# A change to a kernel

A Trainium2 kernel in raw Bass. Each change is traced through the code before it is run; then its result is given, and at the end why.

## The inputs

From the reference program:

~~~python
kernel_name = 'mk_prb_d1_jaxref_r8_b86ce2'
_drawn_inputs = setup_inputs
def setup_inputs(seed: int=0):
    np.random.seed(seed)
    _w = jnp.asarray
    def _L0_attn_setup():
        import jax, jax.numpy as jnp
        import numpy as np
        LN_EPS = 1e-05
        DENOM_EPS = 1e-06
        NUM_HEADS = 16
        def _layer_norm(x, gamma, beta):
            mu = jnp.mean(x, axis=-1, keepdims=True)
            var = jnp.mean(jnp.square(x - mu), axis=-1, keepdims=True)
            return (x - mu) * jax.lax.rsqrt(var + LN_EPS) * gamma + beta
        key = jax.random.key(seed)
        k1, k2, k3 = jax.random.split(key, 3)
        B, L, D = (4, 512, 128)
        x = jax.random.normal(k1, (B, L, D), dtype=jnp.float32)
        gamma = jnp.ones((D,), dtype=jnp.float32)
        beta = jnp.zeros((D,), dtype=jnp.float32)
        Wqkv = jax.random.normal(k2, (D, 3 * D), dtype=jnp.float32) / np.sqrt(D)
        Wout = jax.random.normal(k3, (D, D), dtype=jnp.float32) / np.sqrt(D)
        return {'x': x, 'gamma': gamma, 'beta': beta, 'Wqkv': Wqkv, 'Wout': Wout}
    _L0_attn_in = _L0_attn_setup()
    def _L0_ffn_setup():
        import jax, jax.numpy as jnp
        import numpy as np
        B, C, D = (2, 256, 128)
        I = 256
        E, K = (8, 2)
        CF = 1.25
        key = jax.random.key(seed)
        k1, k2, k3, k4 = jax.random.split(key, 4)
        scale = 0.02
        return {'hidden_states': jax.random.normal(k1, (B, C, D), jnp.float32), 'Wg': jax.random.normal(k2, (E, D), jnp.float32) * scale, 'W1': jax.random.normal(k3, (E, D, 2 * I), jnp.float32) * scale, 'W2': jax.random.normal(k4, (E, I, D), jnp.float32) * scale}
    _L0_ffn_in = _L0_ffn_setup()
    _d = {'L0_attn_x': _L0_attn_in['x'], 'L0_attn_gamma': _L0_attn_in['gamma'], 'L0_attn_beta': _L0_attn_in['beta'], 'L0_attn_Wqkv': _L0_attn_in['Wqkv'], 'L0_attn_Wout': _L0_attn_in['Wout'], 'L0_ffn_Wg': _L0_ffn_in['Wg'], 'L0_ffn_W1': _L0_ffn_in['W1'], 'L0_ffn_W2': _L0_ffn_in['W2']}
    _x0 = _d['L0_attn_x']
    _d['L0_attn_x'] = jax.random.normal(jax.random.fold_in(jax.random.key(seed), 1), (2, 1024, 128), dtype=_x0.dtype)
    del _x0
    return _d
def setup_inputs(seed=0):
    import zlib
    import numpy as np
    out = dict(_drawn_inputs(seed))
    spreads = {'L0_attn_gamma': (1.0, 0.6), 'L0_attn_beta': (0.0, 0.492)}
    factors = {'L0_ffn_Wg': 8.0, 'L0_ffn_W1': 8.0, 'L0_ffn_W2': 8.0}
    for name, (base, spread) in spreads.items():
        noise = np.random.default_rng([zlib.crc32(name.encode()), seed]).standard_normal(out[name].shape)
        drawn = base * np.exp(spread * noise) if base else spread * noise
        out[name] = jnp.asarray(drawn.astype(out[name].dtype))
    for name, factor in factors.items():
        out[name] = (out[name] * factor).astype(out[name].dtype)
    return out
~~~

## The kernel

This version passes the check below. Parts that the changes do not touch are left out, as marked.

~~~python
from contextlib import ExitStack
import concourse.bass as bass
from concourse import mybir
F32 = mybir.dt.float32
F32R = mybir.dt.float32r
F16 = mybir.dt.float16
BF16 = mybir.dt.bfloat16
I32 = mybir.dt.int32
ALU = mybir.AluOpType
ACT = mybir.ActivationFunctionType
AX = mybir.AxisListType
P = 128
LN_EPS = 1e-5
DENOM_EPS = 1e-6
HEADS = 16
TOP_K = 2
CAPACITY_FACTOR = 1.25
GROUP = 4
DENSE = 1
# ... lines 20 to 26 stand in the diff
DROPPED = 16384.0
PARTS = ((0, 3), (3, 2))
TOKEN, RANKS, GATES, ROW = 128, 129, 131, 136
def moe_attention_block(nc, x, gamma, beta, wqkv, wout, wg_t, w1, w2, out):
    B, L, D = x.shape
    N = B * L
    E, _, F2 = w1.shape
    F = F2 // 2
    T = N // P
    G = T // GROUP
    TB = L // P
    CAP = int(N * TOP_K * CAPACITY_FACTOR / E)
    ST = CAP // P
    R = E - DENSE
    RT = R * ST
    HD = D // HEADS
    FC = F // P
# ... lines 44 to 53 stand in the diff
    pieces = [[("queries", g)] for g in range(G)]
    for u in range(U + 2):
# ... lines 56 to 58 left out
    spots = [(s, c, i) for s in range(S) for c in range(FC) for i in range(2)]
# ... lines 60 to 62 left out
    sum_tiles, sums_with = [], {}
    def note_sum(name, tiles):
        sum_tiles.append(tiles)
        sums_with[name] = len(sum_tiles)
    for i in range(EARLY):
        for j in range(GROUP):
            note_sum(("early", i), (all_token_steps[i][1] + j,))
    for s in range(S):
        for c in range(FC):
            for i in range(2):
                for kind, u in pieces_at.get((s, c, i), []):
                    if kind == "projection":
                        note_sum((kind, u), (2 * u, 2 * u + 1))
# ... lines 76 to 92 stand in the diff
        def sem(name):
            return ctx.enter_context(nc.semaphore(name))
        xs = sb("xs", [P, T, D])
        acc = xs
        xa = sb("xa", [P, T, ROW])
        xn = xa[:, :, 0:D]
        xT_hi = sb("xT_hi", [P, N], F32R)
# ... lines 100 to 104 left out
        wqkv_sb = sb("wqkv_sb", [P, QKV])
# ... lines 106 to 108 left out
        wg_sb = sb("wg_sb", [P, E])
        gamma_sb = sb("gamma_sb", [P, 1])
        beta_sb = sb("beta_sb", [P, 1])
        bias = sb("bias", [P, QKV])
        ident = sb("ident", [P, P])
        earlier = sb("earlier", [P, P], BF16)
        ones_bf = sb("ones_bf", [P, P], BF16)
        head_block = sb("head_block", [P, D])
# ... lines 117 to 123 stand in the diff
        unused = sb("unused", [P, 1])
        stats = sb("stats", [P, T, 6])
# ... lines 126 to 132 left out
        rest = sb("rest", [P, T, E])
        eq = sb("eq", [P, T, E])
        chosen = sb("chosen", [P, TOP_K, T, E])
        top = [sb(f"top{k}", [P, T]) for k in range(TOP_K)]
        gap = sb("gap", [P, T])
        gap_exp = sb("gap_exp", [P, T])
        gate_sum = sb("gate_sum", [P, T])
        gate0 = sb("gate0", [P, T])
        assigned = sb("assigned", [P, T, E], BF16)
        kept = sb("kept", [P, T])
        slot_all = sb("slot_all", [P, T, E])
        drop = sb("drop", [P, T, E])
        picked = sb("picked", [P, TOP_K, T, E])
        slot = sb("slot", [P, TOP_K, T])
        slot_i = sb("slot_i", [P, TOP_K, T], I32)
        no_slot = sb("no_slot", [P, TOP_K, T])
        gate_dense = sb("gate_dense", [P, T])
# ... lines 150 to 155 stand in the diff
        y_early = sb("y_early", [P, EARLY, GROUP * P])
        gelu = [sb(f"gelu{i}", [P, GROUP * P]) for i in range(2)]
        hid = [sb(f"hid{i}", [P, FC, GROUP * P]) for i in range(2)]
        pre = sb("pre", [P, T, 2 * D])
        wqkv_g, beta_cols = (pre[:, 0:2, :].rearrange("p t n -> p (t n)")[:, a:b] for a, b in ((0, QKV), (QKV, QKV + P)))
        xT = pre[:, T // 2:T, :].rearrange("p t n -> p (t n)")
        val = sb("val", [P, T, D + 2])
        expo = sb("expo", [P, T, 2 * D])
        qT = sb("qT", [P, N])
        state = [sb(f"state{b}", [P, KVW]) for b in range(B)]
        den = sb("den", [P, 2, HEADS])
        den_inv = sb("den_inv", [P, 2, HEADS])
        att = [sb(f"att{i}", [P, 2, D]) for i in range(2)]
# ... lines 169 to 178 stand in the diff
        w2_in = [sem(f"w2_in{i}") for i in range(2)]
        vacant_stored = sem("vacant_stored")
# ... lines 181 to 188 stand in the diff
        zeros_ready = sem("zeros_ready")
        const_ready = sem("const_ready")
# ... lines 191 to 197 left out
        xn_act_ready = sem("xn_act_ready")
# ... lines 199 to 202 left out
        xT_ready = sem("xT_ready")
        wsmall_ready = sem("wsmall_ready")
        logits_ready = sem("logits_ready")
# ... lines 206 to 209 left out
        gap_ready = sem("gap_ready")
        gap_exp_ready = sem("gap_exp_ready")
# ... lines 212 to 217 stand in the diff
        var2_ready = sem("var2_ready")
        std2_ready = sem("std2_ready")
# ... lines 220 to 237 left out
        early_y = sem("early_y")
        xg_raw = sem("xg_raw")
# ... lines 240 to 245 stand in the diff
        down_done = sem("down_done")
        y_evac = sem("y_evac")
        acc_added = sem("acc_added")
        block = ctx.enter_context(nc.Block())
        @block.sync
        def _(sp):
            for g in range(G):
                sp.dma_start(xs[:, g * GROUP:(g + 1) * GROUP, :],
                             x_tiles[:, g * GROUP:(g + 1) * GROUP, :]).then_inc(x_in[g], 16)
            def load_w1(i):
                sp.dma_start(w1_raw[:, 2 * i:2 * i + 2, :],
                             w1[2 * i:2 * i + 2].rearrange("e p n -> p e n")).then_inc(w1_in[i], 16)
# ... lines 258 to 284 stand in the diff
        @block.gpsimd
        def _(pool):
            count = [0]
            def link(ins):
                count[0] += 1
                ins.then_inc(pool_step, 1)
                pool.wait_ge(pool_step, count[0])
            link(nc.gpsimd.memset(ident[:], 0.0))
# ... lines 293 to 303 stand in the diff
                                    base=0, pattern=[[1, P]], channel_multiplier=-1)
            nc.gpsimd.memset(ones_bf[:], 1.0)
            nc.gpsimd.iota(rank[:], pattern=[[0, T], [-1, E]], base=E, channel_multiplier=0,
                           allow_small_or_imprecise_dtypes=True)
            nc.gpsimd.iota(no_slot[:], pattern=[[N, TOP_K], [P, T]], base=R * CAP, channel_multiplier=1,
                           allow_small_or_imprecise_dtypes=True)
            link(nc.gpsimd.memset(first_slot[:], DROPPED))
            nc.gpsimd.iota(first_slot[:, :, DENSE:E], pattern=[[0, T], [CAP, R]], base=0,
                           channel_multiplier=0, allow_small_or_imprecise_dtypes=True).then_inc(const_ready, 1)
            link(nc.gpsimd.memset(head_cols[:], 1.0))
            link(nc.gpsimd.affine_select(out=head_cols[:], in_=head_cols[:], compare_op=ALU.is_ge, fill=0.0,
                                         base=0, pattern=[[-HD, HEADS]], channel_multiplier=1))
            link(nc.gpsimd.affine_select(out=head_cols[:], in_=head_cols[:], compare_op=ALU.is_ge, fill=0.0,
                                         base=HD - 1, pattern=[[HD, HEADS]], channel_multiplier=-1))
            nc.gpsimd.tensor_copy(head_block[:, :].rearrange("p (h c) -> p h c", h=HEADS),
                                  head_cols[:, :].unsqueeze(2).broadcast_to((P, HEADS, HD))).then_inc(const_ready, 1)
            pool.wait_ge(w1_hi_ready, 1)
            nc.gpsimd.tensor_tensor(w1_lo[:, 0, :], w1_raw[:, 0, :], w1_hi[:, 0, :].bitcast(F32),
                                    ALU.subtract).then_inc(w1_first_ready, 1)
            pool.wait_ge(xT_hi_ready, 1)
# ... lines 324 to 348 stand in the diff
            act.dma_start(wg_sb[:, :], wg_t).then_inc(small_in, 16)
            act.dma_start(gamma_sb[:, :], gamma).then_inc(small_in, 16)
            act.dma_start(beta_sb[:, :], beta).then_inc(small_in, 16)
            act.dma_start(wout_sb[:, :], wout).then_inc(small_in, 16)
            def root(g):
                act.wait_ge(mv_ready, g + 1)
                nc.scalar.activation(std1[:, g * GROUP:(g + 1) * GROUP], mv[:, g * GROUP:(g + 1) * GROUP, 1],
                                     ACT.Sqrt, bias=eps[:, 0:1]).then_inc(std1_ready, 1)
            def normalise(g):
                act.wait_ge(nmi_ready, g + 1)
                for t in range(g * GROUP + 2, (g + 1) * GROUP):
                    ins = nc.scalar.activation(xn[:, t, :], xs[:, t, :], ACT.Identity, scale=inv1[:, t:t + 1],
                                               bias=nmi[:, t:t + 1])
                ins.then_inc(xn_act_ready, 1)
            def transposed(g):
                act.wait_ge(xT_raw, g + 1)
                nc.scalar.activation(xT[:, g * 512:(g + 1) * 512], bank_x[g % 2][:, :],
                                     ACT.Copy).then_inc(xT_ready, 1)
            def upper_transposed(g):
                act.wait_ge(xT_ready, g + 1)
                nc.scalar.activation(xT_hi[:, g * 512:(g + 1) * 512], xT[:, g * 512:(g + 1) * 512],
                                     ACT.Copy).then_inc(xT_hi_ready, 1)
            def upper_w1(e):
                act.wait_ge(w1_in[e // 2], 16)
                nc.scalar.activation(w1_hi[:, e, :], w1_raw[:, e, :], ACT.Copy).then_inc(w1_hi_ready, 1)
# ... lines 374 to 382 left out
            normalise(2)
# ... lines 384 to 402 stand in the diff
                    if i >= 1:
                        act.wait_ge(early_hid, FC * (i - 1) + c + 1)
                    nc.scalar.activation(gelu[c][:, :], bank_h[2 * c][:, :], ACT.Gelu).then_inc(early_gelu, 1)
            nc.scalar.activation(unused[:, :], eps[:, :], ACT.Exp)
            act.wait_ge(inv2_ready, 1)
            def scaled_values(t):
                nc.scalar.activation(val[:, t, 0:D], bank_h[t % 4][:, 2 * D:QKV], ACT.Copy,
                                     scale=inv2[:, t:t + 1]).then_inc(val_ready, 1)
            def early_evacuate(i):
                act.wait_ge(early_down, i + 1)
                nc.scalar.activation(y_early[:, i, :], bank_x[i][:, :], ACT.Copy).then_inc(early_y, 1)
            early_evacuate(0)
            for u in range(U):
                act.wait_ge(pre_ready, 2 * u + 2)
                nc.scalar.activation(expo[:, 2 * u:2 * u + 2, :], pre[:, 2 * u:2 * u + 2, :], ACT.Exp,
                                     bias=minus_one[:, 0:1]).then_inc(exp_ready, 1)
# ... lines 419 to 477 left out
        def _(dve):
            count = [0]
            def link(ins):
                count[0] += 1
                ins.then_inc(dve_step, 1)
                dve.wait_ge(dve_step, count[0])
# ... lines 484 to 494 left out
            def normalise(g):
# ... lines 496 to 503 left out
                ins.then_inc(xn_ready, 1)
# ... lines 505 to 510 left out
            nc.vector.tensor_copy(beta_cols, beta_sb[:, 0:1].broadcast_to((P, P))).then_inc(wsmall_ready, 1)
# ... lines 512 to 514 left out
            link(nc.vector.tensor_tensor(var2[:, :], mv[:, :, 1], inv1[:, :], ALU.mult))
            nc.vector.tensor_tensor(var2[:, :], var2[:, :], inv1[:, :], ALU.mult).then_inc(var2_ready, 1)
            def first_sum(g):
                dve.wait_ge(xn_ready, g + 1)
# ... lines 519 to 568 stand in the diff
                                        xT_hi[:, g * 512:(g + 1) * 512].bitcast(F32),
                                        ALU.subtract).then_inc(xT_late_ready, 1)
            def lower_w1(e):
                dve.wait_ge(w1_hi_ready, e + 1)
                nc.vector.tensor_tensor(w1_lo[:, e, :], w1_raw[:, e, :], w1_hi[:, e, :].bitcast(F32),
                                        ALU.subtract).then_inc(w1_lo_ready, 1)
            def early_hidden(i):
                for c in range(FC):
# ... lines 577 to 584 stand in the diff
            link(nc.vector.tensor_tensor(gate_part[:, :], chosen[:, 1, :, 0], xa[:, :, GATES + 1], ALU.mult))
            link(nc.vector.tensor_tensor(gate_dense[:, :], gate_dense[:, :], gate_part[:, :], ALU.add))
            link(nc.vector.tensor_tensor(gate_dense[:, :], gate_dense[:, :], kept[:, :], ALU.mult))
            early_hidden(1)
            def queries_keys(t):
                dve.wait_ge(qkv_raw, t + 1)
                nc.vector.scalar_tensor_tensor(pre[:, t, :], bank_h[t % 4][:, 0:2 * D], inv2[:, t:t + 1],
                                               bias[:, 0:2 * D], ALU.mult, ALU.add).then_inc(pre_ready, 1)
# ... lines 593 to 596 left out
            dve.wait_ge(bias_ready, 1)
# ... lines 598 to 604 left out
            def before_sum(tiles):
                if sums[0] == 0:
                    dve.wait_ge(acc_ready, G)
# ... lines 608 to 618 stand in the diff
                    dve.wait_ge(att_raw, u + 1)
                    both = bank_a[:, 0:2 * KVW].rearrange("p (t c) -> p t c", t=2)
                    link(nc.vector.tensor_scalar(den[:, :, :], both[:, :, D:KVW], DENOM_EPS, None, ALU.add))
                    link(nc.vector.reciprocal(den_inv[:, :, :], den[:, :, :]))
                    if u >= 2:
                        dve.wait_ge(attT_raw, u - 1)
                    nc.vector.tensor_tensor(
                        att[u % 2][:, :, :].rearrange("p t (h c) -> p t h c", h=HEADS),
                        both[:, :, 0:D].rearrange("p t (h c) -> p t h c", h=HEADS),
                        den_inv[:, :, :].unsqueeze(3).broadcast_to((P, 2, HEADS, HD)), ALU.mult).then_inc(att_ready, 1)
                elif kind == "projection":
                    dve.wait_ge(proj_raw, u + 1)
                    before_sum((2 * u, 2 * u + 1))
                    nc.vector.tensor_tensor(acc[:, 2 * u:2 * u + 2, :], acc[:, 2 * u:2 * u + 2, :],
                                            bank_x[0][:, 0:2 * D].rearrange("p (t d) -> p t d", t=2),
                                            ALU.add).then_inc(acc_added, 1)
            def add_early(i):
                _, t0, nt, _ = all_token_steps[i]
                dve.wait_ge(early_y, i + 1)
                for j in range(nt):
                    before_sum((t0 + j,))
                    nc.vector.scalar_tensor_tensor(
                        acc[:, t0 + j, :], y_early[:, i, j * D:(j + 1) * D], gate_dense[:, t0 + j:t0 + j + 1],
                        acc[:, t0 + j, :], ALU.mult, ALU.add).then_inc(acc_added, 1)
            def states():
                dve.wait_ge(const_ready, 2)
                dve.wait_ge(kv_added, B)
                for b in range(B):
# ... lines 647 to 649 left out
                    nc.vector.tensor_tensor(state[b][:, 0:D], v_bias[b], head_block[:, :], ALU.mult)
                    nc.vector.tensor_scalar(state[b][:, D:KVW], head_cols[:, :], kv[:, D:D + 1], None,
                                            ALU.mult).then_inc(state_ready, 1)
            def split_rows(s):
                r = steps[s][3]
                cols = steps[s][2] * P
                dve.wait_ge(xg_hi_ready, r + 1)
# ... lines 657 to 662 stand in the diff
                link(nc.vector.scalar_tensor_tensor(
                    gate_pair[:, first:first + ST, :], rows[:, first:first + ST, RANKS:RANKS + TOP_K], float(E - e),
                    rows[:, first:first + ST, GATES:GATES + TOP_K], ALU.is_equal, ALU.mult))
                nc.vector.tensor_reduce(gate_slot[:, first:first + ST], gate_pair[:, first:first + ST, :],
                                        AX.X, ALU.add).then_inc(gate_ready, 1)
            def add_dense(s):
                _, t0, nt, r = steps[s]
                if r is not None:
                    return
                dve.wait_ge(down_done, s + 1)
                for j in range(nt):
                    before_sum((t0 + j,))
                    nc.vector.scalar_tensor_tensor(
                        acc[:, t0 + j, :], bank_y[:, j * D:(j + 1) * D], gate_dense[:, t0 + j:t0 + j + 1],
                        acc[:, t0 + j, :], ALU.mult, ALU.add).then_inc(acc_added, 1)
# ... lines 678 to 680 left out
            for s in range(S):
                cols = steps[s][2] * P
                for c in range(FC):
# ... lines 684 to 689 left out
                    nc.vector.tensor_tensor(hid[s % 2][:, c, 0:cols], gelu[i % 2][:, 0:cols],
                                            bank_h[2 * c + 1][:, 0:cols], ALU.mult).then_inc(hid_ready, 1)
# ... lines 692 to 695 left out
                    if c == 0 and s + 1 < S and steps[s + 1][3] is not None:
# ... lines 697 to 707 stand in the diff
                (a_hi, a_lo), (b_hi, b_lo) = halves
# ... lines 709 to 713 left out
            def transpose_group(g):
                pe.wait_ge(xn_ready, g + 1)
                pe.wait_ge(xn_act_ready, g + 1)
                if g >= 2:
                    pe.wait_ge(xT_ready, g - 1)
                for j in range(GROUP):
                    ins = nc.tensor.transpose(bank_x[g % 2][:, j * P:(j + 1) * P], xn[:, g * GROUP + j, :],
                                              ident[:, :])
# ... lines 722 to 743 stand in the diff
                    pe.wait_ge(xT_first_ready, 1)
                else:
                    pe.wait_ge(xT_late_ready, g)
            def qkv_tile(t):
                wait_halves(t // GROUP)
                if t >= 4:
                    pe.wait_ge(val_ready, t - 3)
                product(bank_h[t % 4][:, 0:QKV], (x_halves(t), (wqkv_hi[:, :], wqkv_lo[:, :]))).then_inc(qkv_raw, 1)
            def early_products(i):
                e, t0, _, _ = all_token_steps[i]
                pe.wait_ge(w1_first_ready, 1)
                wait_halves(t0 // GROUP)
                right = xT_hi[:, t0 * P:(t0 + GROUP) * P], xT_lo[:, t0 * P:(t0 + GROUP) * P]
                for c in range(FC):
# ... lines 758 to 763 stand in the diff
                    ins.then_inc(early_up, 1)
            def early_results(i):
                e = all_token_steps[i][0]
                pe.wait_ge(early_hid, FC * (i + 1))
                pe.wait_ge(w2_in[min(e // 2, 1)], 16)
                for j in range(GROUP):
                    for c in range(FC):
                        ins = nc.tensor.matmul(bank_x[i][:, j * D:(j + 1) * D], hid[i][:, c, j * P:(j + 1) * P],
# ... lines 772 to 786 stand in the diff
            pe.wait_ge(wsmall_ready, 2)
            pe.wait_ge(early_gelu, FC * EARLY)
            pe.wait_ge(early_hid, FC * EARLY)
# ... lines 790 to 796 stand in the diff
                                       start=(t % TB == 0), stop=(t % TB == TB - 1))
                if t % TB == TB - 1:
# ... lines 799 to 804 stand in the diff
                    kv_tile(t - KV_LAG)
            for t in range(T - KV_LAG, T):
                kv_tile(t)
            bank_x0_read = [(early_y, EARLY)]
            def attention_piece(kind, u):
                if kind == "queries":
                    if u >= 1:
                        pe.wait_ge(qT_ready, u)
                    else:
                        pe.wait_ge(early_y, EARLY)
                    for j in range(GROUP):
                        ins = nc.tensor.transpose(bank_x[1][:, j * P:(j + 1) * P], pre[:, u * GROUP + j, 0:D],
                                                  ident[:, :])
                    ins.then_inc(qT_raw, 1)
                elif kind == "numerators":
                    if u == 0:
                        pe.wait_ge(bias_ready, 1)
# ... lines 822 to 927 left out
~~~

## The check

Each version is built for the chip and then run in the instruction-level simulator with its race detector on. The run must end, and the outputs must be finite and agree with the reference within bounds. A version can fail by a data race, a semaphore race, a deadlock, NaN or inf, wrong values, a read of memory that it has not written, or a refusal by the build. The simulator fills memory that was never written with NaN and refuses most reads of bytes that still belong to an earlier tile. The race detector takes semaphore waits and drains, with what follows from them, as order. Queue order serves between TensorE's matmuls and transposes, except in the row-tile case below; on another engine it does not order a compute instruction's write after an earlier compute instruction's read, whatever the distance. It also counts as data races, when nothing orders them, two engines on one PSUM bank and 32-partition quadrant, reads included; two matmuls from different row tiles of one tiling mode into one bank and quadrant; and two Pool instructions in which different Q7 cores both read or both write the same 16 partitions, the cores being counted from each operand's start partition. A wait on an engine's compute instruction covers its earlier compute instructions. Most reads of SBUF or PSUM bytes last written under another tensor's name are refused, padding included.

## Change 1, to the kernel above

~~~diff
--- before.py
+++ after.py
@@ -20,7 +20,9 @@
 EARLY = 2
 KV_LAG = 4
 RESULTS_AT = 2
-PIECE_SPOTS = 6
+PIECE_SPOTS = 8
+HALVES = 2
+FRONT = 1
 W1_IN_QKV = {1: 1, 3: 2, 5: 3}
 W1_IN_STEP = {(0, 0): 4, (0, 1): 5, (1, 0): 6, (1, 1): 7}
 LOW_IN_STEP = {(0, 0): 1, (0, 1): 2, (1, 0): 3, (1, 1): 4, (3, 1): 5, (5, 1): 6, (7, 1): 7}
@@ -44,10 +46,13 @@
     QKV = 3 * D
     KVW = D + HEADS
     assert D == P and CAP % P == 0 and sum(n for _, n in PARTS) == ST and N <= 2048 and FC == 2
-    assert TOKEN == D and DENSE == 1 and R % 2 == 1
+    TH = T // HALVES
+    GH = G // HALVES
+    assert TOKEN == D and DENSE == 1
     routed_steps = [(e, j0, nj) for e in range(DENSE, E) for j0, nj in PARTS]
     all_token_steps = [(e, g * GROUP, GROUP, None) for e in range(DENSE) for g in range(G)]
-    steps = all_token_steps[EARLY:] + [(e, j0, nj, r) for r, (e, j0, nj) in enumerate(routed_steps)]
+    steps = all_token_steps[EARLY:EARLY + FRONT] + [(e, j0, nj, r) for r, (e, j0, nj) in enumerate(routed_steps)] \
+        + all_token_steps[EARLY + FRONT:]
     S = len(steps)
     step_of_routed = [s for s in range(S) if steps[s][3] is not None]
     U = T // 2
@@ -76,17 +81,24 @@
         if s >= 1 and steps[s - 1][3] is None:
             for j in range(GROUP):
                 note_sum(("step", s - 1), (steps[s - 1][1] + j,))
-    for side in (1, 0):
+    if steps[-1][3] is None:
+        for j in range(GROUP):
+            note_sum(("step", S - 1), (steps[-1][1] + j,))
+    for k in range(TOP_K):
         for g in range(G):
-            note_sum(("routed", side, g), tuple(range(g * GROUP, (g + 1) * GROUP)))
+            note_sum(("choice", k, g), tuple(range(g * GROUP, (g + 1) * GROUP)))
+    for g in range(G):
+        note_sum(("last", g), tuple(range(g * GROUP, (g + 1) * GROUP)))
     def earlier_sum(index, tiles):
         return max([i + 1 for i in range(index) if set(sum_tiles[i]) & set(tiles)], default=0)
     x_tiles = x.rearrange("b (t p) d -> p (b t) d", p=P)
     out_tiles = out.rearrange("b (t p) d -> p (b t) d", p=P)
     x_slots = nc.dram_tensor("x_slots", [R * CAP + TOP_K * N, ROW], F32).ap()
     x_slots_tiles = x_slots[0:R * CAP, :].rearrange("(r j p) w -> p r j w", p=P, j=ST)
-    y_sums = [nc.dram_tensor(f"y_sums{i}", [N + CAP, D], F32).ap() for i in range(2)]
-    y_sums_tiles = [y.rearrange("(t p) d -> p t d", p=P) for y in y_sums]
+    y_rows = nc.dram_tensor("y_rows", [TOP_K * N + 2 * CAP, D], F32).ap()
+    y_last = nc.dram_tensor("y_last", [TOP_K * N + 2 * CAP, D], F32).ap()
+    y_rows_tiles = y_rows[0:TOP_K * N, :].rearrange("(t p) d -> p t d", p=P)
+    y_last_tiles = y_last[0:N, :].rearrange("(t p) d -> p t d", p=P)
     with ExitStack() as ctx:
         def sb(name, shape, dt=F32):
             return ctx.enter_context(nc.sbuf_tensor(name, shape, dt))
@@ -117,7 +129,7 @@
         head_cols = sb("head_cols", [P, HEADS])
         first_slot = sb("first_slot", [P, T, E])
         rank = sb("rank", [P, T, E])
-        vacant = sb("vacant", [P, ST, ROW])
+        vacant = sb("vacant", [P, 2, ST, ROW])
         zeros = sb("zeros", [P, D])
         eps = sb("eps", [P, 1])
         minus_one = sb("minus_one", [P, 1])
@@ -150,6 +162,8 @@
         gate_part = sb("gate_part", [P, T])
         gate_pair = sb("gate_pair", [P, RT, TOP_K])
         gate_slot = sb("gate_slot", [P, RT])
+        choice_row = sb("choice_row", [P, RT])
+        target_i = sb("target_i", [P, RT], I32)
         rows = sb("rows", [P, RT, ROW])
         xg_hi = [sb(f"xg_hi{i}", [P, 3 * P], F32R) for i in range(2)]
         xg_lo = [sb(f"xg_lo{i}", [P, 3 * P], F32R) for i in range(2)]
@@ -169,10 +183,13 @@
         v_bias = [att[b][:, 0, :] for b in range(B)]
         attT = [sb(f"attT{i}", [P, 2 * P]) for i in range(2)]
         fetched = expo[:, :, :].rearrange("p (k h) c -> p k (h c)", k=2).rearrange("p k (t d) -> p k t d", d=D)
+        fetched_last = qT[:, :].rearrange("p (t d) -> p t d", d=D)
         bank_x = [ctx.enter_context(nc.psum_tensor(f"bank_x{i}", [P, 512], F32)) for i in range(2)]
         bank_h = [ctx.enter_context(nc.psum_tensor(f"bank_h{i}", [P, 512], F32)) for i in range(4)]
         bank_y = ctx.enter_context(nc.psum_tensor("bank_y", [P, 512], F32))
         bank_a = ctx.enter_context(nc.psum_tensor("bank_a", [P, 512], F32))
+        logit_bank = [bank[:, 384:384 + TH * E].rearrange("p (t e) -> p t e", e=E) for bank in (bank_y, bank_a)]
+        before_bank = [bank[:, 0:TH * E].rearrange("p (t e) -> p t e", e=E) for bank in (bank_h[3], bank_y)]
         x_in = [sem(f"x_in{g}") for g in range(G)]
         small_in = sem("small_in")
         w1_in = [sem(f"w1_in{i}") for i in range(E // 2)]
@@ -181,8 +198,10 @@
         zeros_stored = sem("zeros_stored")
         rows_out = sem("rows_out")
         rows_in = [sem(f"rows_in{e}") for e in range(R)]
-        y_added = [sem(f"y_added{i}") for i in range(2)]
-        fetched_in = [[sem(f"fetched_in{i}_{g}") for g in range(G)] for i in range(2)]
+        y_stored = [sem(f"y_stored{i}") for i in range(2)]
+        y_last_stored = sem("y_last_stored")
+        fetched_in = [[sem(f"fetched_in{k}_{g}") for g in range(G)] for k in range(TOP_K)]
+        last_in = [sem(f"last_in{g}") for g in range(G)]
         out_stored = sem("out_stored")
         ident_ready = sem("ident_ready")
         vacant_ready = sem("vacant_ready")
@@ -212,6 +231,7 @@
         assigned_ready = sem("assigned_ready")
         before_ready = sem("before_ready")
         slots_ready = sem("slots_ready")
+        kept_ready = sem("kept_ready")
         inv2_ready = sem("inv2_ready")
         bias_raw = sem("bias_raw")
         bias_ready = sem("bias_ready")
@@ -240,6 +260,7 @@
         xg_hi_ready = sem("xg_hi_ready")
         xg_lo_ready = sem("xg_lo_ready")
         gate_ready = sem("gate_ready")
+        target_ready = sem("target_ready")
         up_done = sem("up_done")
         gelu_ready = sem("gelu_ready")
         hid_ready = sem("hid_ready")
@@ -258,27 +279,35 @@
             load_w1(0)
             sp.dma_start(w2_sb[:, 0:2, :, :],
                          w2[0:2].rearrange("e (c p) d -> p e c d", p=P)).then_inc(w2_in[0], 16)
-            sp.wait_ge(vacant_ready, 1)
+            sp.wait_ge(vacant_ready, 2)
             for r in range(R):
-                sp.dma_start(x_slots_tiles[:, r, :, :], vacant[:, :, :]).then_inc(vacant_stored, 16)
+                sp.dma_start(x_slots_tiles[:, r, :, :], vacant[:, r % 2, :, :]).then_inc(vacant_stored, 16)
             for i in range(1, E // 2):
                 load_w1(i)
             sp.dma_start(w2_sb[:, 2:E, :, :],
                          w2[2:E].rearrange("e (c p) d -> p e c d", p=P)).then_inc(w2_in[1], 16)
             sp.wait_ge(zeros_ready, 1)
-            for i in range(2):
-                sp.dma_start(y_sums_tiles[i][:, :, :],
-                             zeros[:, :].unsqueeze(1).broadcast_to((P, T + ST, D))).then_inc(zeros_stored, 16)
+            for k in range(TOP_K):
+                sp.dma_start(y_rows_tiles[:, k * T:(k + 1) * T, :],
+                             zeros[:, :].unsqueeze(1).broadcast_to((P, T, D))).then_inc(zeros_stored, 16)
+            sp.dma_start(y_last_tiles[:, :, :],
+                         zeros[:, :].unsqueeze(1).broadcast_to((P, T, D))).then_inc(zeros_stored, 16)
             sp.wait_ge(rows_out, 16 * TOP_K * T)
             for r in range(R):
                 sp.dma_start(rows[:, r * ST:(r + 1) * ST, :], x_slots_tiles[:, r, :, :]).then_inc(rows_in[r], 16)
-            for i in (1, 0):
-                sp.wait_ge(y_added[i], 16 * ST * len(range(i, R, 2)))
+            for i in range(2):
+                sp.wait_ge(y_stored[i], 16 * ST * len(range(i, R - 1, 2)))
+            for k in range(TOP_K):
                 for g in range(G):
-                    sp.dma_start(fetched[:, i, g * GROUP:(g + 1) * GROUP, :],
-                                 y_sums_tiles[i][:, g * GROUP:(g + 1) * GROUP, :]).then_inc(fetched_in[i][g], 16)
+                    sp.dma_start(fetched[:, k, g * GROUP:(g + 1) * GROUP, :],
+                                 y_rows_tiles[:, k * T + g * GROUP:k * T + (g + 1) * GROUP, :]
+                                 ).then_inc(fetched_in[k][g], 16)
+            sp.wait_ge(y_last_stored, 16 * ST)
             for g in range(G):
-                sp.wait_ge(acc_added, sums_with["routed", 0, g])
+                sp.dma_start(fetched_last[:, g * GROUP:(g + 1) * GROUP, :],
+                             y_last_tiles[:, g * GROUP:(g + 1) * GROUP, :]).then_inc(last_in[g], 16)
+            for g in range(G):
+                sp.wait_ge(acc_added, sums_with["last", g])
                 sp.dma_start(out_tiles[:, g * GROUP:(g + 1) * GROUP, :],
                              acc[:, g * GROUP:(g + 1) * GROUP, :]).then_inc(out_stored, 16)
             sp.wait_ge(out_stored, 16 * G)
@@ -293,11 +322,12 @@
             nc.gpsimd.affine_select(out=ident[:], in_=ident[:], compare_op=ALU.not_equal, fill=1.0,
                                     base=0, pattern=[[-1, P]], channel_multiplier=1).then_inc(ident_ready, 1)
             link(nc.gpsimd.memset(vacant[:], 0.0))
-            nc.gpsimd.iota(vacant[:, :, TOKEN:TOKEN + 1].bitcast(I32), pattern=[[P, ST], [0, 1]], base=N,
-                           channel_multiplier=1).then_inc(vacant_ready, 1)
+            for i in range(2):
+                nc.gpsimd.iota(vacant[:, i, :, TOKEN:TOKEN + 1], pattern=[[P, ST], [0, 1]], base=TOP_K * N + i * CAP,
+                               channel_multiplier=1, allow_small_or_imprecise_dtypes=True).then_inc(vacant_ready, 1)
             link(nc.gpsimd.memset(xa[:, :, D:ROW], 0.0))
-            nc.gpsimd.iota(xa[:, :, TOKEN:TOKEN + 1].bitcast(I32), pattern=[[P, T], [0, 1]], base=0,
-                           channel_multiplier=1)
+            nc.gpsimd.iota(xa[:, :, TOKEN:TOKEN + 1], pattern=[[P, T], [0, 1]], base=0,
+                           channel_multiplier=1, allow_small_or_imprecise_dtypes=True)
             nc.gpsimd.memset(zeros[:], 0.0).then_inc(zeros_ready, 1)
             link(nc.gpsimd.memset(earlier[:], 1.0))
             nc.gpsimd.affine_select(out=earlier[:], in_=earlier[:], compare_op=ALU.is_gt, fill=0.0,
@@ -324,25 +354,26 @@
             nc.gpsimd.tensor_tensor(xT_lo[:, 0:512], xT[:, 0:512], xT_hi[:, 0:512].bitcast(F32),
                                     ALU.subtract).then_inc(xT_first_ready, 1)
             pool.wait_ge(vacant_stored, 16 * R)
-            pool.wait_ge(xn_act_ready, G)
-            for k in range(TOP_K):
-                pool.wait_ge(slots_ready, k + 1)
-                for t in range(T):
-                    nc.gpsimd.indirect_dma_start(
-                        x_slots, bass.IndirectOffsetOnAxis(ap=slot_i[:, k, t:t + 1], axis=0), xa[:, t, :], None,
-                    ).then_inc(rows_out, 16)
-            pool.wait_ge(zeros_stored, 16 * 2)
+            for h in range(HALVES):
+                pool.wait_ge(xn_act_ready, (h + 1) * GH)
+                for k in range(TOP_K):
+                    pool.wait_ge(slots_ready, TOP_K * h + k + 1)
+                    for t in range(h * TH, (h + 1) * TH):
+                        nc.gpsimd.indirect_dma_start(
+                            x_slots, bass.IndirectOffsetOnAxis(ap=slot_i[:, k, t:t + 1], axis=0), xa[:, t, :], None,
+                        ).then_inc(rows_out, 16)
+            pool.wait_ge(zeros_stored, 16 * (TOP_K + 1))
             for r in range(R):
-                if r >= 2:
-                    pool.wait_ge(y_added[r % 2], 16 * ST * (r // 2))
+                if 2 <= r < R - 1:
+                    pool.wait_ge(y_stored[r % 2], 16 * ST * (r // 2))
+                pool.wait_ge(target_ready, r + 1)
                 for i, (j0, nj) in enumerate(PARTS):
                     pool.wait_ge(y_evac, len(PARTS) * r + i + 1)
                     for n in range(r * ST + j0, r * ST + j0 + nj):
                         nc.gpsimd.indirect_dma_start(
-                            y_sums[r % 2],
-                            bass.IndirectOffsetOnAxis(ap=rows[:, n, TOKEN:TOKEN + 1].bitcast(I32), axis=0),
-                            rows[:, n, 0:D], None, compute_op=ALU.add,
-                        ).then_inc(y_added[r % 2], 16)
+                            y_rows if r < R - 1 else y_last,
+                            bass.IndirectOffsetOnAxis(ap=target_i[:, n:n + 1], axis=0), rows[:, n, 0:D], None,
+                        ).then_inc(y_stored[r % 2] if r < R - 1 else y_last_stored, 16)
         @block.scalar
         def _(act):
             act.dma_start(wqkv_sb[:, :], wqkv).then_inc(small_in, 16)
@@ -384,19 +415,23 @@
             transposed(1)
             normalise(3)
             transposed(2)
-            upper_w1(0)
             act.wait_ge(var2_ready, 1)
             nc.scalar.activation(std2[:, :], var2[:, :], ACT.Sqrt, bias=eps[:, 0:1]).then_inc(std2_ready, 1)
+            nc.scalar.activation(unused[:, :], eps[:, :], ACT.Exp)
+            transposed(3)
+            upper_w1(0)
             upper_transposed(0)
-            transposed(3)
-            nc.scalar.activation(unused[:, :], eps[:, :], ACT.Exp)
+            def gap_power(h):
+                act.wait_ge(gap_ready, h + 1)
+                nc.scalar.activation(gap_exp[:, h * TH:(h + 1) * TH], gap[:, h * TH:(h + 1) * TH],
+                                     ACT.Exp).then_inc(gap_exp_ready, 1)
+            gap_power(0)
             for g in range(1, G):
                 upper_transposed(g)
+            gap_power(1)
             act.wait_ge(bias_raw, 1)
-            nc.scalar.activation(bias[:, 0:2 * D], bank_a[:, 0:2 * D], ACT.Copy, bias=1.0)
-            nc.scalar.activation(bias[:, 2 * D:QKV], bank_a[:, 2 * D:QKV], ACT.Copy).then_inc(bias_ready, 1)
-            act.wait_ge(gap_ready, 1)
-            nc.scalar.activation(gap_exp[:, :], gap[:, :], ACT.Exp).then_inc(gap_exp_ready, 1)
+            nc.scalar.activation(bias[:, 0:2 * D], bank_x[1][:, 0:2 * D], ACT.Copy, bias=1.0)
+            nc.scalar.activation(bias[:, 2 * D:QKV], bank_x[1][:, 2 * D:QKV], ACT.Copy).then_inc(bias_ready, 1)
             for i in range(EARLY):
                 for c in range(FC):
                     act.wait_ge(early_up, FC * i + c + 1)
@@ -519,50 +554,68 @@
                 dve.wait_ge(xn_act_ready, g + 1)
                 nc.vector.tensor_tensor(acc[:, g * GROUP:(g + 1) * GROUP, :], xs[:, g * GROUP:(g + 1) * GROUP, :],
                                         xn[:, g * GROUP:(g + 1) * GROUP, :], ALU.add).then_inc(acc_ready, 1)
-            for g in range(G - 1):
-                first_sum(g)
+            first_sum(0)
+            first_sum(1)
+            def of_half(ap, h):
+                return ap[:, h * TH:(h + 1) * TH]
+            def over_experts(ap):
+                return ap.unsqueeze(2).broadcast_to((P, TH, E))
+            def choose(h):
+                scores = logits = logit_bank[h]
+                for k in range(TOP_K):
+                    first = of_half(xa, h)[:, :, RANKS + k]
+                    link(nc.vector.tensor_reduce(of_half(top[k], h), scores, AX.X, ALU.max))
+                    if k == 1:
+                        nc.vector.tensor_tensor(of_half(gap, h), of_half(top[1], h), of_half(top[0], h),
+                                                ALU.subtract).then_inc(gap_ready, 1)
+                    link(nc.vector.tensor_tensor(of_half(eq, h), scores, over_experts(of_half(top[k], h)), ALU.is_equal))
+                    link(nc.vector.tensor_tensor(of_half(eq, h), of_half(eq, h), of_half(rank, h), ALU.mult))
+                    link(nc.vector.tensor_reduce(first, of_half(eq, h), AX.X, ALU.max))
+                    link(nc.vector.tensor_tensor(of_half(chosen[:, k, :, :], h), of_half(eq, h), over_experts(first),
+                                                 ALU.is_equal))
+                    if k == 0:
+                        link(nc.vector.scalar_tensor_tensor(of_half(rest, h), of_half(chosen[:, 0, :, :], h), -3e38, logits,
+                                                            ALU.mult, ALU.add))
+                        scores = of_half(rest, h)
+                nc.vector.tensor_tensor(of_half(assigned, h), of_half(chosen[:, 0, :, :], h),
+                                        of_half(chosen[:, 1, :, :], h), ALU.add).then_inc(assigned_ready, 1)
+            def gates(h):
+                dve.wait_ge(gap_exp_ready, h + 1)
+                link(nc.vector.tensor_scalar(of_half(gate_sum, h), of_half(gap_exp, h), 1.0, None, ALU.add))
+                link(nc.vector.reciprocal(of_half(gate0, h), of_half(gate_sum, h)))
+                nc.vector.tensor_copy(of_half(xa, h)[:, :, GATES], of_half(gate0, h))
+                nc.vector.tensor_tensor(of_half(xa, h)[:, :, GATES + 1], of_half(gate0, h), of_half(gap_exp, h), ALU.mult)
+            def slots(h):
+                dve.wait_ge(before_ready, h + 1)
+                before = before_bank[h]
+                nc.vector.tensor_scalar(of_half(drop, h), before, float(CAP), DROPPED, ALU.is_ge, ALU.mult)
+                link(nc.vector.tensor_tensor(of_half(slot_all, h), before, of_half(first_slot, h), ALU.add))
+                link(nc.vector.tensor_tensor(of_half(slot_all, h), of_half(slot_all, h), of_half(drop, h), ALU.add))
+                for k in range(TOP_K):
+                    taken = of_half(picked[:, k, :, :], h)
+                    link(nc.vector.tensor_tensor(taken, of_half(chosen[:, k, :, :], h), of_half(slot_all, h), ALU.mult))
+                    link(nc.vector.tensor_reduce(of_half(slot[:, k, :], h), taken, AX.X, ALU.add))
+                    nc.vector.tensor_tensor(of_half(slot_i[:, k, :], h), of_half(slot[:, k, :], h),
+                                            of_half(no_slot[:, k, :], h), ALU.min).then_inc(slots_ready, 1)
+                nc.vector.tensor_scalar(of_half(kept, h), before[:, :, 0], float(CAP), None,
+                                        ALU.is_lt).then_inc(kept_ready, 1)
+            dve.wait_ge(const_ready, 1)
+            dve.wait_ge(logits_ready, 1)
+            choose(0)
+            gates(0)
+            slots(0)
+            first_sum(2)
             dve.wait_ge(std2_ready, 1)
             nc.vector.reciprocal(inv2[:, :], std2[:, :]).then_inc(inv2_ready, 1)
+            dve.wait_ge(logits_ready, 2)
+            choose(1)
+            gates(1)
+            first_sum(3)
+            slots(1)
             link(nc.vector.tensor_scalar(wqkv_g, wqkv_sb[:, :], gamma_sb[:, 0:1], None, ALU.mult))
             link(nc.vector.tensor_copy(wqkv_hi[:, :], wqkv_g))
             nc.vector.tensor_tensor(wqkv_lo[:, :], wqkv_g, wqkv_hi[:, :].bitcast(F32),
                                     ALU.subtract).then_inc(wsmall_ready, 1)
-            first_sum(G - 1)
-            def over_experts(ap):
-                return ap.unsqueeze(2).broadcast_to((P, T, E))
-            dve.wait_ge(const_ready, 1)
-            dve.wait_ge(logits_ready, 1)
-            scores = logits = bank_y[:, 0:T * E].rearrange("p (t e) -> p t e", e=E)
-            for k in range(TOP_K):
-                first = xa[:, :, RANKS + k]
-                link(nc.vector.tensor_reduce(top[k][:, :], scores, AX.X, ALU.max))
-                if k == 1:
-                    nc.vector.tensor_tensor(gap[:, :], top[1][:, :], top[0][:, :], ALU.subtract).then_inc(gap_ready, 1)
-                link(nc.vector.tensor_tensor(eq[:, :, :], scores, over_experts(top[k][:, :]), ALU.is_equal))
-                link(nc.vector.tensor_tensor(eq[:, :, :], eq[:, :, :], rank[:, :, :], ALU.mult))
-                link(nc.vector.tensor_reduce(first, eq[:, :, :], AX.X, ALU.max))
-                link(nc.vector.tensor_tensor(chosen[:, k, :, :], eq[:, :, :], over_experts(first), ALU.is_equal))
-                if k == 0:
-                    link(nc.vector.scalar_tensor_tensor(rest[:, :, :], chosen[:, 0, :, :], -3e38, logits,
-                                                        ALU.mult, ALU.add))
-                    scores = rest[:, :, :]
-            nc.vector.tensor_tensor(assigned[:, :, :], chosen[:, 0, :, :], chosen[:, 1, :, :],
-                                    ALU.add).then_inc(assigned_ready, 1)
-            dve.wait_ge(gap_exp_ready, 1)
-            link(nc.vector.tensor_scalar(gate_sum[:, :], gap_exp[:, :], 1.0, None, ALU.add))
-            link(nc.vector.reciprocal(gate0[:, :], gate_sum[:, :]))
-            nc.vector.tensor_copy(xa[:, :, GATES], gate0[:, :])
-            nc.vector.tensor_tensor(xa[:, :, GATES + 1], gate0[:, :], gap_exp[:, :], ALU.mult)
-            dve.wait_ge(before_ready, 1)
-            before = bank_y[:, 128:128 + T * E].rearrange("p (t e) -> p t e", e=E)
-            nc.vector.tensor_scalar(drop[:, :, :], before, float(CAP), DROPPED, ALU.is_ge, ALU.mult)
-            link(nc.vector.tensor_tensor(slot_all[:, :, :], before, first_slot[:, :, :], ALU.add))
-            link(nc.vector.tensor_tensor(slot_all[:, :, :], slot_all[:, :, :], drop[:, :, :], ALU.add))
-            for k in range(TOP_K):
-                link(nc.vector.tensor_tensor(picked[:, k, :, :], chosen[:, k, :, :], slot_all[:, :, :], ALU.mult))
-                link(nc.vector.tensor_reduce(slot[:, k, :], picked[:, k, :, :], AX.X, ALU.add))
-                nc.vector.tensor_tensor(slot_i[:, k, :], slot[:, k, :], no_slot[:, k, :], ALU.min).then_inc(slots_ready, 1)
-            nc.vector.tensor_scalar(kept[:, :], before[:, :, 0], float(CAP), None, ALU.is_lt).then_inc(slots_ready, 1)
             def lower_transposed(g):
                 dve.wait_ge(xT_hi_ready, g + 1)
                 nc.vector.tensor_tensor(xT_lo[:, g * 512:(g + 1) * 512], xT[:, g * 512:(g + 1) * 512],
@@ -577,8 +630,8 @@
                     dve.wait_ge(early_gelu, FC * i + c + 1)
                     nc.vector.tensor_tensor(hid[i % 2][:, c, :], gelu[c][:, :], bank_h[2 * c + 1][:, :],
                                             ALU.mult).then_inc(early_hid, 1)
+            early_hidden(0)
             lower_transposed(1)
-            early_hidden(0)
             lower_transposed(2)
             lower_transposed(3)
             link(nc.vector.tensor_tensor(gate_dense[:, :], chosen[:, 0, :, 0], xa[:, :, GATES], ALU.mult))
@@ -608,11 +661,11 @@
                 elif earlier_sum(sums[0], tiles):
                     dve.wait_ge(acc_added, earlier_sum(sums[0], tiles))
                 sums[0] += 1
-            def add_fetched(side, g):
+            def add_rows(name, g, arrived, came):
                 group = slice(g * GROUP, (g + 1) * GROUP)
-                dve.wait_ge(fetched_in[side][g], 16)
+                dve.wait_ge(arrived, 16)
                 before_sum(tuple(range(g * GROUP, (g + 1) * GROUP)))
-                nc.vector.tensor_tensor(acc[:, group, :], acc[:, group, :], fetched[:, side, group, :],
+                nc.vector.tensor_tensor(acc[:, group, :], acc[:, group, :], came[:, group, :],
                                         ALU.add).then_inc(acc_added, 1)
             def attention_piece(kind, u):
                 if kind == "numerators":
@@ -657,6 +710,15 @@
                 nc.vector.tensor_tensor(xg_lo[r % 2][:, 0:cols], bank_x[0][:, 0:cols],
                                         xg_hi[r % 2][:, 0:cols].bitcast(F32),
                                         ALU.subtract).then_inc(xg_lo_ready, 1)
+            def slot_targets(e):
+                tiles = slice((e - DENSE) * ST, (e - DENSE + 1) * ST)
+                if e < E - 1:
+                    link(nc.vector.tensor_scalar(choice_row[:, tiles], rows[:, tiles, RANKS + 1], float(E - e), float(N),
+                                                 ALU.is_equal, ALU.mult))
+                    ins = nc.vector.tensor_tensor(target_i[:, tiles], choice_row[:, tiles], rows[:, tiles, TOKEN], ALU.add)
+                else:
+                    ins = nc.vector.tensor_copy(target_i[:, tiles], rows[:, tiles, TOKEN])
+                ins.then_inc(target_ready, 1)
             def slot_gates(e):
                 first = (e - DENSE) * ST
                 dve.wait_ge(rows_in[e - DENSE], 16)
@@ -697,11 +759,15 @@
                         split_rows(s + 1)
                         if steps[s + 1][1] == 0:
                             slot_gates(steps[s + 1][0])
+                            slot_targets(steps[s + 1][0])
                 if s >= 1:
                     add_dense(s - 1)
-            for side in (1, 0):
+            add_dense(S - 1)
+            for k in range(TOP_K):
                 for g in range(G):
-                    add_fetched(side, g)
+                    add_rows(("choice", k, g), g, fetched_in[k][g], fetched[:, k, :, :])
+            for g in range(G):
+                add_rows(("last", g), g, last_in[g], fetched_last)
         @block.tensor
         def _(pe):
             def product(dst, halves):
@@ -722,22 +788,37 @@
                 ins.then_inc(xT_raw, 1)
             def logits_group(g):
                 pe.wait_ge(xT_ready, g + 1)
+                h = g // GH
                 for t in range(g * GROUP, (g + 1) * GROUP):
-                    ins = nc.tensor.matmul(bank_y[:, t * E:(t + 1) * E], xT[:, t * P:(t + 1) * P], wg_sb[:, :],
+                    ins = nc.tensor.matmul(logit_bank[h][:, t - h * TH, :], xT[:, t * P:(t + 1) * P], wg_sb[:, :],
                                            start=True, stop=True)
-                if g == G - 1:
+                if g % GH == GH - 1:
                     ins.then_inc(logits_ready, 1)
+            def earlier_choices(h):
+                pe.wait_ge(assigned_ready, h + 1)
+                before = before_bank[h]
+                t0 = h * TH
+                nc.tensor.matmul(before, earlier[:, :], assigned[:, t0:t0 + TH, :], start=True, stop=False)
+                for t in range(t0 + TH - 1):
+                    first = max(t + 1, t0)
+                    ins = nc.tensor.matmul(before[:, first - t0:, :], ones_bf[:, :],
+                                           assigned[:, t:t + 1, :].broadcast_to((P, t0 + TH - first, E)),
+                                           start=False, stop=(t == t0 + TH - 2))
+                ins.then_inc(before_ready, 1)
             pe.wait_ge(ident_ready, 1)
             transpose_group(0)
             transpose_group(1)
             pe.wait_ge(wsmall_ready, 1)
             logits_group(0)
+            logits_group(1)
             transpose_group(2)
-            logits_group(1)
             transpose_group(3)
+            pe.wait_ge(const_ready, 1)
             logits_group(2)
+            earlier_choices(0)
             logits_group(3)
-            nc.tensor.matmul(bank_a[:, 0:QKV], beta_cols, wqkv_sb[:, :],
+            pe.wait_ge(xT_ready, G)
+            nc.tensor.matmul(bank_x[1][:, 0:QKV], beta_cols, wqkv_sb[:, :],
                              start=True, stop=True).then_inc(bias_raw, 1)
             def wait_halves(g):
                 if g == 0:
@@ -758,6 +839,9 @@
                     if i >= 1:
                         pe.wait_ge(early_gelu, FC * (i - 1) + c + 1)
                         pe.wait_ge(early_hid, FC * (i - 1) + c + 1)
+                    if (i, c) == (0, 1):
+                        earlier_choices(1)
+                        pe.wait_ge(kept_ready, 1)
                     for h, first in enumerate((c * P, F + c * P)):
                         left = w1_hi[:, e, first:first + P], w1_lo[:, e, first:first + P]
                         ins = product(bank_h[2 * c + h][:, :], (left, right))
@@ -772,15 +856,6 @@
                                                w2_sb[:, e, c, :], start=(c == 0), stop=(c == FC - 1))
                 ins.then_inc(early_down, 1)
             early_products(0)
-            pe.wait_ge(const_ready, 1)
-            pe.wait_ge(assigned_ready, 1)
-            before = bank_y[:, 128:128 + T * E]
-            nc.tensor.matmul(before, earlier[:, :], assigned[:, :, :], start=True, stop=False)
-            for t in range(T - 1):
-                ins = nc.tensor.matmul(before[:, (t + 1) * E:].rearrange("p (t e) -> p t e", e=E), ones_bf[:, :],
-                                       assigned[:, t:t + 1, :].broadcast_to((P, T - 1 - t, E)),
-                                       start=False, stop=(t == T - 2))
-            ins.then_inc(before_ready, 1)
             early_products(1)
             pe.wait_ge(xT_ready, G)
             early_results(0)
@@ -790,7 +865,7 @@
             def kv_tile(t):
                 b = t // TB
                 if t == 0:
-                    pe.wait_ge(slots_ready, TOP_K + 1)
+                    pe.wait_ge(kept_ready, HALVES)
                 pe.wait_ge(qk_ready, t // 2 + 1)
                 pe.wait_ge(val_ready, t + 1)
                 ins = nc.tensor.matmul(bank_y[:, b * (D + 2):(b + 1) * (D + 2)], pre[:, t, D:2 * D], val[:, t, :],
@@ -799,6 +874,7 @@
                     ins.then_inc(kv_added, 1)
             for t in range(T):
                 if t == RESULTS_AT:
+                    pe.wait_ge(bias_ready, 1)
                     early_results(1)
                 qkv_tile(t)
                 if t >= KV_LAG:
~~~

### Trace

1. Hunks in order.
- Constants: PIECE_SPOTS 8, HALVES 2, FRONT 1. Dense steps become one in front and one at the end.
- Sums: "choice" and "last" entries. DRAM: `y_rows` and `y_last` replace `y_sums`.
- SBUF: `vacant` doubled, `choice_row`, `target_i`; `fetched_last` aliases `qT`.
- PSUM: logits go to bank_y and bank_a columns 384:448, counts to bank_h[3] and bank_y 0:64, bias to bank_x[1].
- Semaphores: y_stored, y_last_stored, last_in, kept_ready, target_ready.
- SP: stores and fetches. Pool: float token iotas, scatter by halves, plain result scatter.
- ACT: reordered, `gap_power`. DVE: `choose/gates/slots` per half, `slot_targets`, `add_rows`. PE: `earlier_choices`, moved waits.

2. Numbers. N=2048, T=16, G=4, CAP=640, ST=5, R=7, TH=8, GH=2. `steps` is dense group 2, fourteen routed steps (s=1..14), dense group 3 (s=15); S=16. The note order puts step 0 at s=1 and step 15 after the loop. DVE runs `add_dense(s - 1)` inside the loop and `add_dense(S - 1)` after it, and then choice and last. The indices agree.

3. Space. The gaps match names used elsewhere (xT_lo, w1 trio and w2; wqkv_hi, wqkv_lo and wout; mv and six [P,T] tensors). Padding small tensors to 32 bytes:
- xs 8192, xa 8704, xT pair 16384, w1 49152, w2 8192, wqkv three 4608, wout 512: 95744.
- wg, gamma, beta 96; bias 1536; ident, earlier, ones, head_block 1536; head_cols 64; first_slot, rank 1024; vacant 5440; zeros 512; three scalars 96: 106048.
- stats and its seven followers 896; routing tensors through gate_part 5312: 112256.
- gate_pair 288, gate_slot 160, new pair 320, rows 19040, xg 6144: 138208.
- y_early 4096, gelu 4096, hid 8192, pre 16384, val 8320, expo 16384, qT 8192, state 1152, den pair 256, att and attT 4096: 209376.

The SBUF page of the Trainium skill gives about 208 KiB, 212992 bytes. It fits by about 3.6 KB.

4. Does the PE/ACT/DVE order form a cycle? PE transposes groups 0 to 3, runs logits 2, and then waits assigned_ready 1. `choose(0)` needs logits_ready 1, given after logits group 1, and const_ready 1, for which Pool waits on no other engine. `gates(0)` waits gap_exp_ready 1; ACT reaches `gap_power(0)` after transposed(3), whose transposes precede `earlier_choices(0)`. `slots(0)` waits before_ready 1, then given. `choose(1)` needs logits group 3, which follows on PE. `gap_power(1)` comes after upper_transposed 1..3, needing only xT_ready. `slots(1)` waits before_ready 2, issued in `early_products(0)` at c=1 after assigned_ready 2 and kept_ready 1. Both precede `slots(1)` on DVE. The first product also needs Pool's w1_first_ready and xT_first_ready, whose ACT producers sit before gap_power(0). `early_hidden(0)` before `lower_transposed(1)` needs early_products(0) and ACT's Gelu of it, neither of which waits for `lower_transposed(1)`. No cycle.

5. Bank conflicts, which the PSUM page says depend on bank and quadrant rather than address.
- bank_y: DVE reads logits 0 in choose(0); PE's next write is earlier_choices(1), after assigned_ready 2. kv_tile(0) waits kept_ready 2, after the count reads.
- bank_a: logits 2 and 3 are written there; choose(1) waits logits_ready 2. Later numerators follow kv_tile's kept_ready 2 on PE.
- bank_h[3]: written by earlier_choices(0), read by slots(0); product c=1 follows `pe.wait_ge(kept_ready, 1)`.
- bank_x[1]: bias product after xT_ready 4; ACT reads it; early_results(1) follows `pe.wait_ge(bias_ready, 1)`, while early_results(0) uses bank_x[0].

Each is closed by its wait.

6. Are the counts right? For h=1 the first matmul covers tiles 8..15 with start; t=0..7 add to all eight, and t=14 adds to tile 15 alone, with stop. h=0 runs t=0..6. No other start touches the bank meanwhile: c=0 products are complete and use bank_h[0] and bank_h[1]. Shapes are 8 by 8 on both sides. Totals equal the earlier-token counts.

7. DVE hazards. `gap`, `drop`, gates and `kept` are unlinked writes; each later DVE reader stands behind a link that covers them. Every in-place `eq` update follows a linked writer. Halves touch disjoint bytes, so Pool's DMAs on half 0 of `xa` and `slot_i` do not meet half 1 writes. Pool waits `slots_ready` 1,2 then 3,4, and xn_act_ready 2 then 4; gates precede slots, so the rows are complete. Each VectorE instruction takes at most one PSUM tensor.

8. Targets. Rank for expert e is 8-e, so a second choice gives 2048+token, else token. Vacant rows hold rank 0 and tokens 4096+640i+0..639, at most 5375 of 5376 rows. Float iota values are exact. Conversion to I32 has the form `slot_i` uses. `slot_targets` follows slot_gates' rows_in wait, and Pool waits target_ready r+1. Expert 7 writes y_last by token alone, and a token picks it at most once.

9. Do scatters collide? Within y_rows each token and choice has one expert. Same-parity experts share vacant rows, and r=2..5 wait y_stored of 80 per earlier expert: 0,2,4 and 1,3,5. Totals 240 each match `range(i, R - 1, 2)`. At each wait no later increments to that semaphore are in flight. Zeroing is covered by zeros_stored 48. Rows fetched (4096 and 2048) are all zeroed first.

10. Aliases. `fetched` over expo is written after experts through r=5 are stored, long after `elu` has read expo. `fetched_last` over qT waits y_last_stored 80, which follows y_evac 14 and so PE's step 14. Whether every numerators piece sits before that depends on omitted lines 60 to 62; the front-loaded piece schedule gives no sign otherwise.

11. Expert 1 now starts at s=1. LOW_IN_STEP gives lower 1 and 2 at s=0, 3 and 4 at s=1, 5 at s=3, 6 at s=5, 7 at s=7; first uses are steps 1,3,5,7,9,11,13, all later. `split_rows(1)` at s=0 needs the row scatter, which does not wait on steps.

12. The final dense step relies on omitted ACT and PE lines for skipping evacuation at s=15 and for freeing bank_y. Printed DVE code tests `steps[...][3]` generically; nothing printed breaks.

13. No fault follows from the printed lines. The riskiest new access is bank_h[3], holding counts just before a product, closed by `pe.wait_ge(kept_ready, 1)`. The remaining doubt is the omitted step code; the forecast is a pass.

Verdict before the run: it passes the check (chance of passing: 84 in 100).

### Result

The version passed the check. It also gave the right result on a Trainium2 chip.

## Why change 1 passed

A near version failed with a semaphore race:

~~~text
SemaphoreRace: Pool (I-282) waits for semaphore $121 y_stored >= 80, which can be met by Pool (I-248) (incremented it to 16), Pool (I-251) (incremented it to 32), Pool (I-254) (incremented it to 48), Pool (I-258) (incremented it to 64), Pool (I-261) (incremented it to 80) and also by Pool (I-266) (incremented it to 96), Pool (I-269) (incremented it to 112), Pool (I-272) (incremented it to 128), Pool (I-276) (incremented it to 144), Pool (I-279) (incremented it to 160): on hardware the wait may pass after either.
~~~

From that version to this one:

~~~diff
--- before.py
+++ after.py
@@ -199,5 +199,5 @@
         rows_out = sem("rows_out")
         rows_in = [sem(f"rows_in{e}") for e in range(R)]
-        y_stored = sem("y_stored")
+        y_stored = [sem(f"y_stored{i}") for i in range(2)]
         y_last_stored = sem("y_last_stored")
         fetched_in = [[sem(f"fetched_in{k}_{g}") for g in range(G)] for k in range(TOP_K)]
@@ -296,5 +296,6 @@
             for r in range(R):
                 sp.dma_start(rows[:, r * ST:(r + 1) * ST, :], x_slots_tiles[:, r, :, :]).then_inc(rows_in[r], 16)
-            sp.wait_ge(y_stored, 16 * ST * (R - 1))
+            for i in range(2):
+                sp.wait_ge(y_stored[i], 16 * ST * len(range(i, R - 1, 2)))
             for k in range(TOP_K):
                 for g in range(G):
@@ -365,5 +366,5 @@
             for r in range(R):
                 if 2 <= r < R - 1:
-                    pool.wait_ge(y_stored, 16 * ST * (r - 1))
+                    pool.wait_ge(y_stored[r % 2], 16 * ST * (r // 2))
                 pool.wait_ge(target_ready, r + 1)
                 for i, (j0, nj) in enumerate(PARTS):
@@ -373,5 +374,5 @@
                             y_rows if r < R - 1 else y_last,
                             bass.IndirectOffsetOnAxis(ap=target_i[:, n:n + 1], axis=0), rows[:, n, 0:D], None,
-                        ).then_inc(y_stored if r < R - 1 else y_last_stored, 16)
+                        ).then_inc(y_stored[r % 2] if r < R - 1 else y_last_stored, 16)
         @block.scalar
         def _(act):
~~~

The riskiest place is the Pool result scatter. Experts of one parity share vacant rows of `y_rows`, so r must wait until r-2 has landed, while r-1 may still be in flight.

In the near version r=0 to r=5 all raised one `y_stored`, and r=2 waited for 80. The message shows two sets that can meet it: I-248 to I-261, the first five increments, and I-266 to I-279, the next five. By the loop these are r=0 and r=1. Ten DMAs are outstanding on one semaphore, so 80 does not say that r=0 landed. The DMA page of the Trainium skill says the same: two DMAs in flight on one semaphore can fill each other's count, and each in-flight slot needs its own.

Here the increment goes to `y_stored[r % 2]` and the wait is `pool.wait_ge(y_stored[r % 2], 16 * ST * (r // 2))`. Before r=2 only r=0 has raised `y_stored[0]`, five times 16 = 80; before r=4 only r=0 and r=2, 160. Each wait asks for everything issued on its semaphore so far, so no other increments can meet it. SP's last waits ask for 16·5·3 = 240 on each, the full total of three experts, and r=6 uses `y_last_stored`, awaited at 80.

The trace in hindsight. Step 9 decided it: "At each wait no later increments to that semaphore are in flight" is the property the near version lacked.

Loosely worded, step 9: "r=2..5 wait y_stored of 80 per earlier expert: 0,2,4 and 1,3,5". The lists are the two chains of one parity; the waits of r=2..5 themselves cover only r=0 and 2, and r=1 and 3, while r=4 and r=5 are covered by SP's 240.

Inexact, step 4: it puts the kept_ready 1 wait before the instruction that gives before_ready 2. In the code `earlier_choices(1)` waits only for assigned_ready 2, and `pe.wait_ge(kept_ready, 1)` stands after it, before the c=1 product; there is still no cycle.

Step 3 guessed the sizes of left-out buffers. Step 10 left the `qT` readers to omitted lines, step 11 leaned on the left-out use of LOW_IN_STEP, and step 12 on left-out ACT and PE code. The pass settles these doubts for the simulator, and the chip gave the right result.

To carry over. When scatter DMAs of several loop trips raise a semaphore, check at each wait whether increments of another trip, not ordered after the increments that the wait counts, could help to reach the awaited value; if so, one cure is to split the semaphore, as here, so that each wait asks for all issued on it.
